# A change to a kernel

A Trainium2 kernel in Tile for eight cores. Each change is traced through the code before it is run; then its result is given, and at the end why.

## The inputs

From the reference program:

~~~python
kernel_name = 'mk_seq_postln_d1_jaxref_r8_bfee4a'
_drawn_inputs = setup_float32
def setup_float32(seed: int=0):
    np.random.seed(seed)
    _w = jnp.asarray
    def _L0_attn_setup():
        import jax, jax.numpy as jnp
        import numpy as np
        B, L, D, H = (2, 256, 128, 16)
        C = D // H
        SCALE = 1.0 / np.sqrt(D).astype(np.float32)
        key = jax.random.key(0)
        ks = jax.random.split(key, 5)
        return {'x': jax.random.normal(ks[0], (B, L, D), dtype=jnp.float32), 'w_qkv': jax.random.normal(ks[1], (3 * D, D), dtype=jnp.float32) * (1.0 / np.sqrt(D)), 'b_qkv': jax.random.normal(ks[2], (3 * D,), dtype=jnp.float32) * 0.02, 'w_o': jax.random.normal(ks[3], (D, D), dtype=jnp.float32) * (1.0 / np.sqrt(D)), 'b_o': jax.random.normal(ks[4], (D,), dtype=jnp.float32) * 0.02}
    _L0_attn_in = _L0_attn_setup()
    def _L0_ffn_setup():
        import jax, jax.numpy as jnp
        import numpy as np
        NUM_EXPERTS = 8
        N_EMBD = 128
        D_FF = 4 * N_EMBD
        B, S = (4, 256)
        key = jax.random.key(0)
        ks = jax.random.split(key, 6)
        x = jax.random.normal(ks[0], (B, S, N_EMBD), dtype=jnp.float32)
        gate_w = jax.random.normal(ks[1], (N_EMBD, NUM_EXPERTS), dtype=jnp.float32) * 0.02
        w1 = jax.random.normal(ks[2], (NUM_EXPERTS, N_EMBD, D_FF), dtype=jnp.float32) * 0.02
        b1 = jnp.zeros((NUM_EXPERTS, D_FF), dtype=jnp.float32)
        w2 = jax.random.normal(ks[3], (NUM_EXPERTS, D_FF, N_EMBD), dtype=jnp.float32) * 0.02
        b2 = jnp.zeros((NUM_EXPERTS, N_EMBD), dtype=jnp.float32)
        return {'x': x, 'gate_w': gate_w, 'w1': w1, 'b1': b1, 'w2': w2, 'b2': b2}
    _L0_ffn_in = _L0_ffn_setup()
    _d = {'L0_attn_x': _L0_attn_in['x'], 'L0_attn_w_qkv': _L0_attn_in['w_qkv'], 'L0_attn_b_qkv': _L0_attn_in['b_qkv'], 'L0_attn_w_o': _L0_attn_in['w_o'], 'L0_attn_b_o': _L0_attn_in['b_o'], 'L0_ffn_gate_w': _L0_ffn_in['gate_w'], 'L0_ffn_w1': _L0_ffn_in['w1'], 'L0_ffn_b1': _L0_ffn_in['b1'], 'L0_ffn_w2': _L0_ffn_in['w2'], 'L0_ffn_b2': _L0_ffn_in['b2']}
    _x0 = _d['L0_attn_x']
    _d['L0_attn_x'] = jax.random.normal(jax.random.fold_in(jax.random.key(0), 1), (8, 512, 128), dtype=_x0.dtype)
    del _x0
    return _d
def setup_float32(seed=0):
    import zlib
    import numpy as np
    out = dict(_drawn_inputs(seed))
    spreads = {'L0_ffn_b1': (0.0, 0.8), 'L0_ffn_b2': (0.0, 0.477)}
    factors = {'L0_attn_b_qkv': 4.89,
     'L0_attn_b_o': 5.421,
     'L0_ffn_gate_w': 3.068,
     'L0_ffn_w1': 6.179,
     'L0_ffn_w2': 5.617}
    for name, (base, spread) in spreads.items():
        noise = np.random.default_rng([zlib.crc32(name.encode()), seed]).standard_normal(out[name].shape)
        drawn = base * np.exp(spread * noise) if base else spread * noise
        out[name] = jnp.asarray(drawn.astype(out[name].dtype))
    for name, factor in factors.items():
        out[name] = (out[name] * factor).astype(out[name].dtype)
    return out
def setup_inputs():
    return {k: jnp.asarray(v).astype(jnp.bfloat16) for k, v in setup_float32(0).items()}
~~~

## The kernel

This version passes the check below.

~~~python
import numpy as np
import concourse.bass as bass
import concourse.tile as tile
from concourse import mybir
from concourse.libnrt import get_dma_mask_from_physical, PhysicalAddress, ArmIdentity
BF = mybir.dt.bfloat16
F16 = mybir.dt.float16
F32 = mybir.dt.float32
I32 = mybir.dt.int32
U32 = mybir.dt.uint32
AF = mybir.ActivationFunctionType
OP = mybir.AluOpType
AX = mybir.AxisListType
ET = mybir.EngineType
SCALE = float(1.0 / np.sqrt(128.0))
EPS = 1e-5
CAP = 96
NS = 3
CAPB = 64
SAFE = 36.0
def input_shard_spec():
    return {"L0_attn_x": (("core_a", "core_b", "hbm"), None, None)}
def phys_of(arm, logical):
    for k in range(128):
        a = ArmIdentity(arm.node_id_4 * 128 + k, n=512 if arm.node_id_4 else 128)
        if a.logical == logical:
            return k
    raise AssertionError
def kernel(tc, ins, outs):
    nc = tc.nc
    out = outs[0]
    x = ins["L0_attn_x"]
    wqkv, bqkv = ins["L0_attn_w_qkv"], ins["L0_attn_b_qkv"]
    wo, bo = ins["L0_attn_w_o"], ins["L0_attn_b_o"]
    gw, w1, b1, w2, b2 = (ins["L0_ffn_" + k] for k in ("gate_w", "w1", "b1", "w2", "b2"))
    ar = np.arange(128)
    cf = np.zeros((128, 3 * 128 + 4 + 8 + 8 + 8 + 4), np.float32)
    cf[:, 0:128] = np.eye(128)
    cf[:, 128:256] = ar[:, None] < ar[None, :]
    cf[:, 256:384] = (ar[:, None] // 8) == (ar[None, :] // 8)
    for i in range(4):
        cf[:, 384 + i] = ((ar // 8) % 4 == i)
    for e in range(8):
        cf[:, 388 + e] = ar + CAP * e
        cf[0, 396 + e] = CAP * e
        cf[0, 404 + e] = CAPB * e
    for b in range(4):
        cf[:, 412 + b] = ar + 128 * b
    cf_d = nc.inline_tensor(cf, name="constf")
    from contextlib import ExitStack
    with ExitStack() as st:
        P1 = st.enter_context(tc.tile_pool(name="p1", bufs=1))
        PW = st.enter_context(tc.tile_pool(name="pw", bufs=3))
        PP = st.enter_context(tc.tile_pool(name="pp", bufs=8))
        psS = st.enter_context(tc.tile_pool(name="psS", bufs=2, space=bass.MemoryType.PSUM))
        psN = st.enter_context(tc.tile_pool(name="psN", bufs=1, space=bass.MemoryType.PSUM))
        psM = st.enter_context(tc.tile_pool(name="psM", bufs=3, space=bass.MemoryType.PSUM))
        nc.scalar.preload_act_table_set("natural_log_exp_and_others")
        def T(shape, dt, name):
            return P1.tile(shape, dt, name=name)
        x_sb = T([128, 4, 128], BF, "x_sb")
        nc.sync.dma_start(out=x_sb[:], in_=x[0].rearrange("(p t) d -> p t d", p=128))
        wq_sb = T([128, 3, 128], BF, "wq_sb")
        nc.scalar.dma_start(out=wq_sb[:], in_=wqkv[:, :].rearrange("(t p) d -> p t d", p=128))
        bq_sb = T([128, 3], BF, "bq_sb")
        nc.sync.dma_start(out=bq_sb[:], in_=bqkv[:].rearrange("(t p) -> p t", p=128))
        cst = T([128, 416], F32, "cst")
        nc.sync.dma_start(out=cst[:], in_=cf_d[:, :])
        wo_sb = T([128, 128], BF, "wo_sb")
        nc.sync.dma_start(out=wo_sb[:], in_=wo[:, :])
        gw_sb = T([128, 8], BF, "gw_sb")
        nc.sync.dma_start(out=gw_sb[:], in_=gw[:, :])
        w1_sb = T([128, 8, 512], BF, "w1_sb")
        nc.sync.dma_start(out=w1_sb[:], in_=w1[:, :, :].rearrange("e p f -> p e f"))
        bo_sb = T([128, 1], BF, "bo_sb")
        nc.sync.dma_start(out=bo_sb[:], in_=bo[:].rearrange("(e o) -> e o", o=1))
        b1r = T([1, 8, 512], BF, "b1r")
        w2_sb = T([128, 8, 4, 128], BF, "w2_sb")
        b2_sb = T([8, 128], BF, "b2_sb")
        b2r = T([1, 8, 128], BF, "b2r")
        iof = T([128, 128], F32, "iof")
        idb = T([128, 128], BF, "idb")
        z32 = T([128, 512], BF, "z32")
        onz = T([128, 4, 32], BF, "onz")
        vz = T([128, 4, 4, 128], BF, "vz")
        nones = T([128, 128], BF, "nones")
        pones = T([1, 128], BF, "pones")
        mhalf = T([128, 1], F32, "mhalf")
        ebase = T([128, 8], F32, "ebase")
        onesb = T([128, 128], BF, "onesb")
        ones16 = T([128, 128], F16, "ones16")
        onr = T([128, 128], BF, "onr")
        iota8 = T([128, 8], U32, "iota8")
        iosl = T([128, 8 * CAP], F16, "iosl")
        land = T([128, 8, 4, 128], BF, "land")
        bqf = T([128, 3], F32, "bqf")
        def transp(dst, srcs, copy):
            ps = psM.tile([128, 512], BF, name="ps_t", tag="m")
            for n, s in enumerate(srcs):
                nc.tensor.transpose(ps[:, n * 128:(n + 1) * 128], s, idb[:])
            copy(dst, ps[:, 0:128 * len(srcs)])
        xT = T([128, 512], BF, "xT")
        wT = T([128, 384], BF, "wT")
        qT = T([128, 512], BF, "qT")
        kT = T([128, 512], BF, "kT")
        kTm = T([128, 4, 512], BF, "kTm")
        def proj(k):
            ps = psM.tile([128, 512], F32, name="ps_q", tag="m")
            nc.tensor.matmul(ps[:], lhsT=wT[:, k * 128:(k + 1) * 128], rhs=xT[:], start=True, stop=True)
            return ps
        with tc.manual_schedule(engines={ET.Activation, ET.PE, ET.DVE, ET.Pool}):
            nc.gpsimd.iota(iof[:], pattern=[[1, 128]], base=0, channel_multiplier=-1, allow_small_or_imprecise_dtypes=True)
            nc.vector.memset(z32[:], 0.0)
            nc.vector.tensor_scalar(idb[:], iof[:], 0.0, None, op0=OP.is_equal)
            warm = psS.tile([128, 2, 512], F32, name="S")
            for k in range(8):
                nc.tensor.matmul(warm[:, k % 2, :], lhsT=z32[:, 0:128], rhs=z32[:], start=True, stop=True)
            nc.gpsimd.memset(vz[:].rearrange("p a b c -> p (a b c)").bitcast(U32), 0)
            nc.gpsimd.tensor_copy(bqf[:], bq_sb[:])
            nc.vector.memset(onz[:], 0.0)
            for i in range(4):
                nc.vector.memset(onz[:, i, 8 * i:8 * i + 8], 1.0)
            nc.vector.memset(nones[:], -1.0 / 128)
            nc.vector.memset(pones[:], 1.0 / 128)
            nc.vector.memset(mhalf[:], -0.5)
            nc.vector.memset(ebase[:], float(np.e))
            nc.vector.memset(onesb[:], 1.0)
            nc.vector.memset(ones16[:], 1.0)
            nc.vector.memset(onr[:], 0.0)
            nc.vector.memset(onr[0:1, :], 1.0)
            nc.vector.memset(onr[32:33, :], 1.0)
            transp(xT[:], [x_sb[:, t, :] for t in range(4)], nc.vector.tensor_copy)
            transp(wT[:, 128:256], [wq_sb[:, 1, :]], nc.scalar.copy)
            transp(wT[:, 0:128], [wq_sb[:, 0, :]], nc.scalar.copy)
            psk = proj(1)
            psq = proj(0)
            nc.vector.tensor_scalar(kTm[:, 0, :], psk[:], bqf[:, 1:2], cst[:, 384:385], op0=OP.add, op1=OP.mult)
            nc.scalar.activation(qT[:], psq[:], AF.Identity, bias=bqf[:, 0:1])
            nc.scalar.activation(kT[:], psk[:], AF.Identity, bias=bqf[:, 1:2])
            transp(wT[:, 256:384], [wq_sb[:, 2, :]], nc.vector.tensor_copy)
        nc.sync.dma_start(out=b1r[:], in_=b1[:, :].rearrange("(o e) f -> o e f", o=1))
        nc.sync.dma_start(out=w2_sb[:], in_=w2[:, :, :].rearrange("e (c p) d -> p e c d", p=128))
        nc.sync.dma_start(out=b2_sb[:], in_=b2[:, :])
        nc.sync.dma_start(out=b2r[:], in_=b2[:, :].rearrange("(o e) d -> o e d", o=1))
        def keep_warm(n):
            ps = psM.tile([128, 512], F32, name="ps_d", tag="m")
            for k in range(n):
                nc.tensor.matmul(ps[:], lhsT=z32[:, 0:128], rhs=z32[:], start=True, stop=True)
        def v_proj():
            psv = psM.tile([128, 512], F32, name="ps_v", tag="m")
            for mc in range(4):
                sl = slice(mc * 128, (mc + 1) * 128)
                nc.tensor.matmul(psv[:, sl], lhsT=xT[:, sl], rhs=wT[:, 256:384], start=True, stop=True)
            for i in range(4):
                src = psv[:].rearrange("p (m j c) -> p m j c", m=4, j=4)[:, :, :, 8 * i:8 * i + 8]
                dst = vz[:, i].rearrange("p m (j c) -> p m j c", j=4)[:, :, :, 8 * i:8 * i + 8]
                nc.vector.tensor_copy(dst, src)
                if i < 3:
                    nc.vector.tensor_scalar(kTm[:, i + 1, :], kT[:], cst[:, 385 + i:386 + i], None, op0=OP.mult)
        WG = T([128, 136], BF, "WG")
        WGl = T([128, 8], BF, "WGl")
        XG = T([128, 136], BF, "XG")
        brow = T([128, 136], BF, "brow")
        csn = T([128, 8], F32, "csn")
        trib = T([128, 128], BF, "trib")
        blkb = T([128, 128], BF, "blkb")
        id16 = T([128, 128], F16, "id16")
        baser = T([128, 2, 8], BF, "baser")
        flag = T([128, 1], I32, "flag")
        fb = T([128, 1], F32, "fb")
        w1p = T([128, 8, 512], BF, "w1p")
        sq = T([128, 2, 512], BF, "sq")
        mm = T([128, 2], F32, "mm")
        bd = T([128, 1], F32, "bd")
        def pool_a():
            nc.gpsimd.memset(brow[:], 0.0)
            nc.gpsimd.tensor_scalar(XG[:, 0:128], cst[:, 0:128], 2.0, None, op0=OP.mult)
            nc.gpsimd.tensor_scalar(XG[:, 128:136], gw_sb[:], 2.0, None, op0=OP.mult)
            nc.gpsimd.iota(iota8[:], pattern=[[1, 8]], base=0, channel_multiplier=0, allow_small_or_imprecise_dtypes=True)
            nc.gpsimd.iota(iosl[:], pattern=[[1, 8 * CAP]], base=0, channel_multiplier=0, allow_small_or_imprecise_dtypes=True)
            nc.gpsimd.tensor_copy(trib[:], cst[:, 128:256])
            nc.gpsimd.tensor_copy(baser[:].rearrange("p a b -> p (a b)"), cst[:, 396:412])
            nc.gpsimd.tensor_copy(id16[:], cst[:, 0:128])
            nc.gpsimd.tensor_copy(blkb[:], cst[:, 256:384])
        def pool_b():
            nc.gpsimd.tensor_tensor(sq[:, 0, :], qT[:], qT[:], op=OP.mult)
            nc.gpsimd.tensor_tensor(sq[:, 1, :], kT[:], kT[:], op=OP.mult)
        def pool_c():
            nc.gpsimd.memset(land[:].rearrange("p a b c -> p (a b c)").bitcast(U32), 0)
        def derived_a():
            transp(WG[:, 0:128], [wo_sb[:]], nc.vector.tensor_copy)
            psg = psM.tile([128, 16], F32, name="ps_wg", tag="m")
            nc.tensor.matmul(psg[:, 0:8], lhsT=wo_sb[:], rhs=gw_sb[:], start=True, stop=True)
            nc.tensor.matmul(psg[:, 8:16], lhsT=onesb[:], rhs=gw_sb[:], start=True, stop=True)
            nc.vector.tensor_copy(WG[:, 128:136], psg[:, 0:8])
            nc.vector.tensor_tensor(WGl[:], psg[:, 0:8], WG[:, 128:136], op=OP.subtract)
            nc.vector.tensor_scalar(csn[:], psg[:, 8:16], -1.0, None, op0=OP.mult)
        def derived_b():
            psb = psM.tile([1, 136], F32, name="ps_br", tag="m")
            kw = dict(skip_group_check=True)
            nc.tensor.matmul(psb[:, 0:128], lhsT=bo_sb[:], rhs=idb[:], start=True, stop=False, **kw)
            nc.tensor.matmul(psb[:, 128:136], lhsT=bo_sb[:], rhs=gw_sb[:], start=False, stop=False, **kw)
            nc.tensor.matmul(psb[:, 128:136], lhsT=bq_sb[:, 2:3], rhs=WGl[:], start=False, stop=False, **kw)
            nc.tensor.matmul(psb[:], lhsT=bq_sb[:, 2:3], rhs=WG[:], start=False, stop=True, **kw)
            nc.vector.tensor_copy(brow[0:1, :], psb[:])
            nc.vector.tensor_tensor(brow[32:33, :], psb[:], brow[0:1, :], op=OP.subtract)
        def guard(n):
            ps = psM.tile([128, 512], F32, name="ps_bd", tag="m")
            nc.tensor.matmul(ps[:], lhsT=blkb[:], rhs=sq[:, n, :], start=True, stop=True)
            nc.vector.tensor_reduce(mm[:, n:n + 1], ps[:], axis=AX.X, op=OP.max)
            if n == 1:
                nc.vector.tensor_tensor(bd[:], mm[:, 0:1], mm[:, 1:2], op=OP.mult)
        def guard_flag():
            db = T([128, 128], BF, "db")
            nc.vector.tensor_scalar(db[:], idb[:], bd[:], None, op0=OP.mult)
            ps2 = psM.tile([128, 128], F32, name="ps_bd2", tag="m")
            nc.tensor.matmul(ps2[:], lhsT=onesb[:], rhs=db[:], start=True, stop=True)
            bm = T([128, 1], F32, "bm")
            nc.vector.tensor_reduce(bm[:], ps2[:], axis=AX.X, op=OP.max)
            nc.vector.tensor_scalar(fb[:], bm[:], (SAFE / SCALE) ** 2, None, op0=OP.is_gt)
        def fold_mm(e):
            ps = psM.tile([128, 512], F32, name="ps_w1", tag="m")
            nc.tensor.matmul(ps[:], lhsT=nones[:], rhs=w1_sb[:, e, :], start=True, stop=False)
            nc.tensor.matmul(ps[:], lhsT=pones[:], rhs=b1r[0:1, e, :], start=False, stop=True)
            return ps
        def fold_add(e, ps):
            nc.vector.tensor_tensor(w1p[:, e, :], ps[:], w1_sb[:, e, :], op=OP.add)
        headsT = T([128, 512], BF, "headsT")
        x1 = T([128, 5, 128], F32, "x1")
        x1b = T([128, 5, 128], BF, "x1b")
        pw_ = T([128, 5], F32, "pw_")
        oh = T([128, 5, 8], BF, "oh")
        yo = T([128, 4, 128], BF, "yo")
        perm = T([128, NS, 8 * CAP], BF, "perm")
        posT = T([128, NS * 128], F16, "posT")
        permB = T([128, 512], BF, "permB")
        permTB = T([128, 4, 128], BF, "permTB")
        xsB = T([128, 512], BF, "xsB")
        ysB = T([128, 4, 128], BF, "ysB")
        def qk(u):
            c, i, jp = u // 8, (u // 2) % 4, u % 2
            S = psS.tile([128, 2, 512], F32, name="S")
            for mc in range(4):
                for hh in range(2):
                    r = slice(32 * (2 * jp + hh), 32 * (2 * jp + hh) + 32)
                    nc.tensor.matmul(S[:, hh, mc * 128:(mc + 1) * 128], lhsT=kTm[r, i, mc * 128:(mc + 1) * 128],
                                     rhs=qT[r, c * 128:(c + 1) * 128], start=True, stop=True,
                                     tile_position=(32 * (2 * jp + hh), 0))
            pt = PP.tile([128, 2, 512], BF, name="pt")
            nc.scalar.activation(pt[:], S[:], AF.Exp, scale=SCALE)
            return pt
        def av(nd, i, pts):
            kw = dict(skip_group_check=True)
            for mc in range(4):
                for dn in range(2):
                    for j in range(4):
                        r = slice(32 * j, 32 * j + 32)
                        nc.tensor.matmul(nd[r, dn * 128:(dn + 1) * 128],
                                         lhsT=onz[:, i, :] if dn else vz[:, i, mc, r],
                                         rhs=pts[j // 2][:, j % 2, mc * 128:(mc + 1) * 128],
                                         start=(i == 0 and mc == 0 and dn == 0), stop=(i == 3 and mc == 3),
                                         tile_position=(0, 32 * j), **kw)
        def norm_rc(nd):
            rc = PW.tile([128, 128], F32, name="rc")
            nc.vector.reciprocal(rc[:], nd[:, 128:256])
            return rc
        def norm_mul(t, nd, rc):
            nc.vector.tensor_tensor(headsT[:, t * 128:(t + 1) * 128], nd[:, 0:128], rc[:], op=OP.mult)
        def z_mm(t, xt=None, ht=None):
            sl = slice(t * 128, (t + 1) * 128)
            xt = xT[:, sl] if xt is None else xt
            ht = headsT[:, sl] if ht is None else ht
            pz = psM.tile([128, 136], F32, name="ps_z", tag="m")
            kw = dict(skip_group_check=True)
            nc.tensor.matmul(pz[:], lhsT=xt, rhs=XG[:], start=True, stop=False, **kw)
            nc.tensor.matmul(pz[:], lhsT=onr[:], rhs=brow[:], start=False, stop=False, **kw)
            nc.tensor.matmul(pz[:, 128:136], lhsT=ht, rhs=WGl[:], start=False, stop=False, **kw)
            nc.tensor.matmul(pz[:], lhsT=ht, rhs=WG[:], start=False, stop=True, **kw)
            return pz
        def ln_stats(src, mv=None, rs=None):
            bs = PW.tile([128, 6], F32, name="bs")
            nc.vector.bn_stats(bs[:], src)
            mv = PW.tile([128, 2], F32, name="mv") if mv is None else mv
            nc.vector.bn_aggr(mv[:], bs[:])
            ve = PW.tile([128, 1], F32, name="ve")
            nc.vector.tensor_scalar(ve[:], mv[:, 1:2], EPS, None, op0=OP.add)
            rs = PW.tile([128, 1], F32, name="rs") if rs is None else rs
            nc.gpsimd.tensor_tensor(rs[:], ve[:], mhalf[:], op=OP.pow)
            return mv, rs
        def onehot(t, pz, mv):
            L = PW.tile([128, 8], F32, name="L")
            nc.vector.scalar_tensor_tensor(L[:], csn[:], mv[:, 0:1], pz[:, 128:136], op0=OP.mult, op1=OP.add)
            mx = PW.tile([128, 8], F32, name="mx")
            nc.vector.max(mx[:], L[:])
            ix = PW.tile([128, 8], U32, name="ix")
            nc.vector.max_index(ix[:], mx[:], L[:])
            nc.vector.tensor_tensor(oh[:, t, :], iota8[:], ix[:, 0:1].broadcast_to([128, 8]), op=OP.is_equal)
            return L, mx
        def x1_out(t, pz, mv, rs, which):
            dst = x1b if which == 0 else x1
            nc.vector.tensor_scalar(dst[:, t, :], pz[:, 0:128], mv[:, 0:1], rs[:], op0=OP.subtract, op1=OP.mult)
        def prob_pow(L, mx, rs):
            Ls = PW.tile([128, 8], F32, name="Ls")
            nc.vector.tensor_scalar(Ls[:], L[:], mx[:, 0:1], rs[:], op0=OP.subtract, op1=OP.mult)
            ex = PW.tile([128, 8], F32, name="ex")
            nc.gpsimd.tensor_tensor(ex[:], ebase[:], Ls[:], op=OP.pow)
            return ex
        def prob_sum(t, ex):
            sm = PW.tile([128, 1], F32, name="sm")
            nc.vector.reduce_sum(sm[:], ex[:], axis=AX.X)
            nc.vector.reciprocal(pw_[:, t:t + 1], sm[:])
        def post_dve(t, pz):
            mv, rs = ln_stats(pz[:, 0:128])
            L, mx = onehot(t, pz, mv)
            x1_out(t, pz, mv, rs, 0)
            x1_out(t, pz, mv, rs, 1)
            return prob_pow(L, mx, rs)
        def rank_mm(t):
            pk = psM.tile([128, 8], F32, name="ps_k", tag="m")
            nc.tensor.matmul(pk[:], lhsT=onr[:], rhs=baser[:, t // NS, :], start=True, stop=False)
            for tt in range(t % NS):
                nc.tensor.matmul(pk[:], lhsT=onesb[:], rhs=oh[:, tt, :], start=False, stop=False)
            nc.tensor.matmul(pk[:], lhsT=trib[:], rhs=oh[:, t, :], start=False, stop=True)
            return pk
        def rank_dve(t, pk):
            jk = PW.tile([128, 8], F32, name="jk")
            pos = PW.tile([128, 1], F32, name="pos")
            nc.vector.scalar_tensor_tensor(jk[:], pk[:], 1.0, oh[:, t, :], op0=OP.mult, op1=OP.mult, accum_out=pos[:])
            if t < NS:
                nc.vector.tensor_scalar(perm[:, t, :], iosl[:], pos[:], None, op0=OP.is_equal)
            else:
                nc.vector.tensor_scalar(permB[:], iosl[:, 0:512], pos[:], None, op0=OP.is_equal)
            dp = PW.tile([128, 128], F16, name="dp")
            nc.vector.tensor_scalar(dp[:], id16[:], pos[:], None, op0=OP.mult)
            return dp
        def pos_bc(t, dp):
            pp = psM.tile([128, 128], F32, name="ps_p", tag="m")
            nc.tensor.matmul(pp[:], lhsT=ones16[:], rhs=dp[:], start=True, stop=True)
            sl = slice(t * 128, (t + 1) * 128)
            nc.vector.tensor_copy(posT[:, sl], pp[:])
        def build_permT(es, sl):
            for e in es:
                nc.vector.tensor_scalar(permT[0:CAP, e, sl], posT[0:CAP, sl], cst[0:CAP, 388 + e:389 + e], None, op0=OP.is_equal)
        xs = T([128, 8 * CAP], BF, "xs")
        permT = T([128, 8, NS * 128], BF, "permT")
        H = 4 * CAP
        def gather_mm(h):
            ps = psM.tile([128, H], F32, name="ps_g", tag="m")
            for t in range(NS):
                nc.tensor.matmul(ps[:], lhsT=x1b[:, t, :], rhs=perm[:, t, h * H:(h + 1) * H],
                                 start=(t == 0), stop=(t == NS - 1))
            return ps
        def gather_ev(h, ps):
            nc.vector.tensor_scalar(xs[:, h * H:(h + 1) * H], ps[:], 1.0, None, op0=OP.add)
        def count_max(ts):
            ps = psM.tile([128, 8], F32, name="ps_c", tag="m")
            for t in ts:
                nc.tensor.matmul(ps[:], lhsT=onesb[:], rhs=oh[:, t, :], start=(t == ts[0]), stop=(t == ts[-1]))
            cm = PW.tile([128, 1], F32, name="cm")
            nc.vector.tensor_reduce(cm[:], ps[:], axis=AX.X, op=OP.max)
            return cm
        fb2 = T([128, 1], F32, "fb2")
        def overflow():
            cm = count_max(range(NS))
            nc.vector.tensor_scalar(fb2[:], cm[:], float(CAP), fb[:], op0=OP.is_gt, op1=OP.max)
        def overflow_b():
            cm = count_max([3])
            nc.vector.tensor_scalar(flag[:], cm[:], float(CAPB), fb2[:], op0=OP.is_gt, op1=OP.max)
        def gather_b():
            ps = psM.tile([128, 512], F32, name="ps_g", tag="m")
            nc.tensor.matmul(ps[:], lhsT=x1b[:, 3, :], rhs=permB[:], start=True, stop=True)
            for k in range(2):
                sl = slice(256 * k, 256 * k + 256)
                nc.vector.tensor_scalar(xsB[:, sl], ps[:, sl], 1.0, None, op0=OP.add)
        def permT_b(dp):
            pp = psM.tile([128, 128], F32, name="ps_p", tag="m")
            nc.tensor.matmul(pp[:], lhsT=ones16[:], rhs=dp[:], start=True, stop=True)
            for b in range(4):
                nc.vector.tensor_scalar(permTB[:, b, :], pp[:], cst[:, 412 + b:413 + b], None, op0=OP.is_equal)
        def ffn1_b(k):
            S = psS.tile([128, 2, 512], F32, name="S")
            for e in range(4):
                for c in range(4):
                    o = (e % 2) * 256 + c * 64
                    nc.tensor.matmul(S[:, e // 2, o:o + 64], lhsT=w1p[:, 4 * k + e, c * 128:(c + 1) * 128],
                                     rhs=xsB[:, (4 * k + e) * 64:(4 * k + e) * 64 + 64], start=True, stop=True)
            h = PP.tile([128, 2, 512], BF, name="pt")
            nc.scalar.activation(h[:], S[:], AF.Gelu)
            return h
        def ffn2_b(ps, k, h):
            for q in range(2):
                r = slice(64 * q, 64 * q + 64)
                nc.tensor.matmul(ps[r, :, :], lhsT=onesb[0:1, 0:64], rhs=b2r[0:1, 4 * k + q:4 * k + 4:2, :],
                                 start=True, stop=False, tile_position=(0, 64 * q), skip_group_check=True)
            for e in range(4):
                q = 64 * (e % 2)
                for c in range(4):
                    o = (e % 2) * 256 + c * 64
                    nc.tensor.matmul(ps[q:q + 64, e // 2, :], lhsT=h[:, e // 2, o:o + 64],
                                     rhs=w2_sb[:, 4 * k + e, c, :], start=False, stop=(c == 3),
                                     tile_position=(0, q), skip_group_check=True)
            nc.vector.tensor_copy(ysB[:, 2 * k:2 * k + 2, :], ps[:])
        def combine_b(ps):
            for b in range(4):
                nc.tensor.matmul(ps, lhsT=permTB[:, b, :], rhs=ysB[:, b, :], start=(b == 0), stop=(b == 3))
            nc.vector.scalar_tensor_tensor(acc3[:], ps, pw_[:, 3:4], x1[:, 3, :], op0=OP.mult, op1=OP.add)
        hs = T([128, 8, 4, CAP], BF, "hs")
        def ffn1_sparse(e2):
            S = psS.tile([128, 2, 512], F32, name="S")
            for k in range(2):
                e = 2 * e2 + k
                for c in range(4):
                    nc.tensor.matmul(S[:, k, c * CAP:(c + 1) * CAP], lhsT=w1p[:, e, c * 128:(c + 1) * 128],
                                     rhs=xs[:, e * CAP:(e + 1) * CAP], start=True, stop=True)
            nc.scalar.activation(hs[:, 2 * e2:2 * e2 + 2].rearrange("p a b c -> p a (b c)"), S[:, :, 0:4 * CAP], AF.Gelu)
        ysb = T([128, 8, 128], BF, "ysb")
        def ffn2_sparse_mm(ps, h, ks):
            if ks[0] == 0:
                nc.tensor.matmul(ps[0:CAP].rearrange("p a b -> p (a b)"), lhsT=onesb[0:1, 0:CAP],
                                 rhs=b2r[0:1, 4 * h:4 * h + 4, :].rearrange("p a b -> p (a b)"), start=True, stop=False,
                                 skip_group_check=True)
            for k in ks:
                e = 4 * h + k
                for c in range(4):
                    nc.tensor.matmul(ps[0:CAP, k, :], lhsT=hs[:, e, c, :], rhs=w2_sb[:, e, c, :],
                                     start=False, stop=(c == 3), skip_group_check=True)
        def ffn2_sparse_ev(ps, h, copy):
            copy(ysb[0:CAP, 4 * h:4 * h + 4, :], ps[0:CAP])
        def combine_ps():
            return psS.tile([128, 2, 512], F32, name="S")
        def combine_mm(t, ps):
            for e in range(8):
                nc.tensor.matmul(ps, lhsT=permT[0:CAP, e, t * 128:(t + 1) * 128], rhs=ysb[0:CAP, e, :],
                                 start=(e == 0), stop=(e == 7))
            return ps
        def combine_acc(t, ps):
            a = PW.tile([128, 128], F32, name="acc_s")
            nc.vector.scalar_tensor_tensor(a[:], ps, pw_[:, t:t + 1], x1[:, t, :], op0=OP.mult, op1=OP.add)
            return a
        def final_out(dst, a, mv, rs):
            nc.vector.tensor_scalar(dst, a[:], mv[:, 0:1], rs[:], op0=OP.subtract, op1=OP.mult)
        x1T = T([128, 128], BF, "x1T")
        def x1_transpose(t):
            ps = psM.tile([128, 128], BF, name="ps_xt", tag="m")
            nc.tensor.transpose(ps[:], x1b[:, t, :], idb[:])
            nc.vector.tensor_scalar(x1T[:], ps[:], 1.0, None, op0=OP.add)
        def ffn1_dense(e2):
            S = psS.tile([128, 2, 512], F32, name="S")
            for k in range(2):
                e = e2 * 2 + k
                for c in range(4):
                    nc.tensor.matmul(S[:, k, c * 128:(c + 1) * 128], lhsT=w1p[:, e, c * 128:(c + 1) * 128],
                                     rhs=x1T[:], start=True, stop=True)
            h = PP.tile([128, 2, 512], BF, name="pt")
            nc.scalar.activation(h[:], S[:], AF.Gelu)
            return h
        acc3 = T([128, 128], F32, "acc3")
        mv3 = T([128, 2], F32, "mv3")
        rs3 = T([128, 1], F32, "rs3")
        def dense_init(t):
            G = PW.tile([128, 8], F32, name="G")
            nc.vector.tensor_scalar(G[:], oh[:, t, :], pw_[:, t:t + 1], None, op0=OP.mult)
            psg = psM.tile([8, 128], F32, name="ps_gt", tag="m")
            nc.tensor.transpose(psg[:], G[:], cst[:, 0:128])
            GT = PW.tile([8, 128], BF, name="GT")
            nc.vector.tensor_copy(GT[:], psg[:])
            psb = psM.tile([128, 128], F32, name="ps_b", tag="m")
            nc.tensor.matmul(psb[:], lhsT=GT[:], rhs=b2_sb[:], start=True, stop=True)
            acc = acc3
            nc.vector.tensor_tensor(acc[:], psb[:], x1[:, t, :], op=OP.add)
            return G, acc
        def ffn2_dense_mm(e2, h):
            psy = psM.tile([128, 2, 128], F32, name="ps_y", tag="m")
            for k in range(2):
                for c in range(4):
                    nc.tensor.matmul(psy[:, k, :], lhsT=h[:, k, c * 128:(c + 1) * 128], rhs=w2_sb[:, 2 * e2 + k, c, :],
                                     start=(c == 0), stop=(c == 3))
            return psy
        def ffn2_dense_acc(e2, psy, G, acc):
            for k in range(2):
                e = 2 * e2 + k
                nc.vector.scalar_tensor_tensor(acc[:], psy[:, k, :], G[:, e:e + 1], acc[:], op0=OP.mult, op1=OP.add)
        def ffn2_dense(e2, h, G, acc):
            ffn2_dense_acc(e2, ffn2_dense_mm(e2, h), G, acc)
        def exact_tile(t):
            qf = T([128, 128], BF, "qf")
            nc.vector.tensor_copy(qf[:], qT[:, bass.ds(t * 128, 128)])
            xf = T([128, 128], BF, "xf")
            nc.vector.tensor_copy(xf[:], xT[:, bass.ds(t * 128, 128)])
            ph = psM.tile([128, 128], F32, name="ps_h", tag="m")
            for j in range(4):
                for i in range(4):
                    r = slice(32 * j, 32 * j + 32)
                    d0 = 32 * j + 8 * i
                    S = psS.tile([128, 2, 512], F32, name="S")
                    nc.tensor.matmul(S[:, 0, :], lhsT=qf[r, :], rhs=kTm[r, i, :], start=True, stop=True,
                                     tile_position=(32 * j, 0))
                    m = PW.tile([128, 1], F32, name="em")
                    nc.vector.reduce_max(m[:], S[:, 0, :], axis=AX.X)
                    nm = PW.tile([128, 1], F32, name="enm")
                    nc.vector.tensor_scalar(nm[:], m[:], -SCALE, None, op0=OP.mult)
                    pe = PP.tile([128, 2, 512], BF, name="pt")
                    dn = PW.tile([128, 1], F32, name="edn")
                    nc.scalar.activation(pe[:, 0, :], S[:, 0, :], AF.Exp, bias=nm[:], scale=SCALE, accum_out=dn[:])
                    rd = PW.tile([128, 1], F32, name="erd")
                    nc.vector.reciprocal(rd[:], dn[:])
                    nc.vector.tensor_scalar(pe[:, 0, :], pe[:, 0, :], rd[:], None, op0=OP.mult)
                    pst = psM.tile([128, 512], BF, name="ps_et", tag="m")
                    for mc in range(4):
                        nc.tensor.transpose(pst[:, mc * 128:(mc + 1) * 128], pe[:, 0, mc * 128:(mc + 1) * 128], idb[:])
                    nc.vector.tensor_copy(pe[:, 1, :], pst[:])
                    for mc in range(4):
                        nc.tensor.matmul(ph[:, d0:d0 + 8], lhsT=pe[:, 1, mc * 128:(mc + 1) * 128],
                                         rhs=vz[:, i, mc, d0:d0 + 8], start=(mc == 0), stop=(mc == 3))
            hb = PW.tile([128, 128], BF, name="hb")
            nc.vector.tensor_copy(hb[:], ph[:])
            hf = T([128, 128], BF, "hf")
            transp(hf[:], [hb[:]], nc.vector.tensor_copy)
            prob_sum(4, post_dve(4, z_mm(4, xf[:], hf[:])))
            x1_transpose(4)
            G, acc = dense_init(4)
            for e2 in range(4):
                ffn2_dense(e2, ffn1_dense(e2), G, acc)
            yt = T([128, 128], BF, "yt")
            ln_stats(acc[:], mv3, rs3)
            final_out(yt[:], acc, mv3, rs3)
            nc.vector.tensor_copy(yo[:, bass.ds(t, 1), :].rearrange("p o d -> p (o d)"), yt[:])
        def exact_all():
            with tc.For_i(0, 4, 1) as t:
                exact_tile(t)
        with tc.manual_schedule(engines={ET.Activation, ET.PE, ET.DVE, ET.Pool}):
            pts = {0: qk(0), 1: qk(1)}
            pool_a()
            v_proj()
            keep_warm(4)
            nds, ex, dp = {}, {}, {}
            def attn_qk(P):
                for u in (2 * P + 2, 2 * P + 3):
                    if u < 32:
                        pts[u] = qk(u)
            def attn_av(P):
                c, i = P // 4, P % 4
                if i == 0:
                    nds[c] = psN.tile([128, 512], F32, name="nd", tag="nd")
                av(nds[c], i, (pts.pop(2 * P), pts.pop(2 * P + 1)))
            folds = {1: (0, 1), 2: (2,), 3: (3, 4), 4: (5,), 6: (6,), 7: (7,)}
            for P in range(15):
                attn_qk(P)
                c, i = P // 4 - 1, P % 4
                if P == 0:
                    keep_warm(4)
                if i != 0 or P == 0:
                    if i == 1 and P > 1:
                        attn_av(P - 1)
                    attn_av(P)
                if i == 3:
                    norm_mul(P // 4, nds[P // 4], norm_rc(nds[P // 4]))
                if P == 0:
                    derived_a()
                if P == 2:
                    derived_b()
                if P in (9, 10):
                    guard(P - 9)
                if P == 13:
                    guard_flag()
                for e in folds.get(P, ()):
                    fold_add(e, fold_mm(e))
                if c >= 0 and i == 0:
                    ex[c] = post_dve(c, z_mm(c))
                    if c == 0:
                        pool_b()
                    if c == 1:
                        pool_c()
                if c >= 0 and i == 1:
                    dp[c] = rank_dve(c, rank_mm(c))
                if c >= 0 and i == 2:
                    pos_bc(c, dp[c])
                    prob_sum(c, ex[c])
                if P == 8:
                    build_permT(range(8), slice(0, 128))
                if P == 11:
                    build_permT(range(8), slice(128, 256))
                if P == 14:
                    overflow()
                    gather_ev(0, gather_mm(0))
                    g1 = gather_mm(1)
            attn_av(15)
            rc3 = norm_rc(nds[3])
            gather_ev(1, g1)
            norm_mul(3, nds[3], rc3)
            ffn1_sparse(0)
            ffn1_sparse(1)
            pz = z_mm(3)
            build_permT(range(0, 2), slice(256, 384))
            ffn1_sparse(2)
            mv, rs = ln_stats(pz[:, 0:128])
            L, mx = onehot(3, pz, mv)
            x1_out(3, pz, mv, rs, 0)
            ys0 = psM.tile([128, 4, 128], F32, name="ps_ys", tag="m")
            ffn2_sparse_mm(ys0, 0, (0, 1))
            dpB = rank_dve(3, rank_mm(3))
            ex3 = prob_pow(L, mx, rs)
            ffn1_sparse(3)
            gather_b()
            ffn2_sparse_mm(ys0, 0, (2, 3))
            hB = [ffn1_b(0)]
            permT_b(dpB)
            ffn2_sparse_ev(ys0, 0, nc.scalar.copy)
            hB.append(ffn1_b(1))
            x1_out(3, pz, mv, rs, 1)
            build_permT(range(2, 8), slice(256, 384))
            ys1 = psM.tile([128, 4, 128], F32, name="ps_ys", tag="m")
            ffn2_sparse_mm(ys1, 1, (0, 1, 2, 3))
            ffn2_sparse_ev(ys1, 1, nc.vector.tensor_copy)
            prob_sum(3, ex3)
            overflow_b()
            cb0 = combine_ps()
            ffn2_b(psN.tile([128, 2, 128], F32, name="ps_y3", tag="nd"), 0, hB[0])
            a0 = combine_acc(0, combine_mm(0, cb0[:, 0, 0:128]))
            f0 = ln_stats(a0[:])
            ffn2_b(psM.tile([128, 2, 128], F32, name="ps_y3", tag="m"), 1, hB[1])
            a1 = combine_acc(1, combine_mm(1, cb0[:, 1, 0:128]))
            f1 = ln_stats(a1[:])
            final_out(yo[:, 0, :], a0, *f0)
            cb1 = combine_ps()
            combine_b(cb1[:, 0, 0:128])
            ln_stats(acc3[:], mv3, rs3)
            final_out(yo[:, 1, :], a1, *f1)
            a2 = combine_acc(2, combine_mm(2, cb1[:, 1, 0:128]))
            f2 = ln_stats(a2[:])
            final_out(yo[:, 2, :], a2, *f2)
            rv = nc.values_load(flag[0:1, 0:1], min_val=0, max_val=1, skip_runtime_bounds_check_because="0 or 1 by is_gt")
            with tc.If(rv > 0, preferred_fallthrough_block=False):
                exact_all()
            final_out(yo[:, 3, :], acc3, mv3, rs3)
        with tc.collective(replica_groups=[list(range(8))], shared_outs=[land[:]], sems=1) as cc:
            (sem,) = cc.sems
            for arm in tc.SwitchCoreId([ET.Pool], n=128):
                rank = arm.logical % 8
                base = arm.logical - rank
                root = phys_of(arm, base)
                if rank != 0:
                    pa = PhysicalAddress.from_phys(root)
                    cc.remote_dma(land[:, rank], yo[:], remote_sem=sem, pid=pa.pnc, routing_id=pa.rid,
                                  dma_engine_mask=get_dma_mask_from_physical(int(arm) % 128, root))
                else:
                    cc.wait_entry_barrier(synchronizes=[land[:]])
                    inc = 0
                    for r in range(1, 8):
                        inc += bin(get_dma_mask_from_physical(phys_of(arm, base + r), int(arm) % 128)).count("1")
                    cc.wait_inc(sem, inc, acquire=[land[:]])
        ov = out[:, :, :].rearrange("r (p t) d -> p r t d", p=128)
        nc.sync.dma_start(out=ov[:, 0], in_=yo[:])
        nc.scalar.dma_start(out=ov[:, 1:8], in_=land[:, 1:8])
~~~

## The check

Each version is built for the chip and then run in the instruction-level simulator with its race detector on. The run must end, and the outputs must be finite and agree with the reference within bounds. A version can fail by a data race, a semaphore race, a deadlock, NaN or inf, wrong values, a read of memory that it has not written, or a refusal by the build. The simulator fills memory that was never written with NaN and refuses most reads of bytes that still belong to an earlier tile. Tile gives a tile its slot at its first write; tiles of one tag take their slots in the order in which the code first writes them, while other ready work may be reordered; a deadlock over slots is found when the kernel is built. The race detector takes semaphore waits and drains, with what follows from them, as order. Queue order serves between TensorE's matmuls and transposes, except in the row-tile case below; on another engine it does not order a compute instruction's write after an earlier compute instruction's read, whatever the distance. It also counts as data races, when nothing orders them, two engines on one PSUM bank and 32-partition quadrant, reads included; two matmuls from different row tiles of one tiling mode into one bank and quadrant; and two Pool instructions in which different Q7 cores both read or both write the same 16 partitions, the cores being counted from each operand's start partition. A wait on an engine's compute instruction covers its earlier compute instructions. Most reads of SBUF or PSUM bytes last written under another tensor's name are refused, padding included.

## Change 1, to the kernel above

~~~diff
--- before.py
+++ after.py
@@ -53,8 +53,8 @@
         PW = st.enter_context(tc.tile_pool(name="pw", bufs=3))
         PP = st.enter_context(tc.tile_pool(name="pp", bufs=8))
         psS = st.enter_context(tc.tile_pool(name="psS", bufs=2, space=bass.MemoryType.PSUM))
-        psN = st.enter_context(tc.tile_pool(name="psN", bufs=1, space=bass.MemoryType.PSUM))
-        psM = st.enter_context(tc.tile_pool(name="psM", bufs=3, space=bass.MemoryType.PSUM))
+        psN = st.enter_context(tc.tile_pool(name="psN", bufs=2, space=bass.MemoryType.PSUM))
+        psM = st.enter_context(tc.tile_pool(name="psM", bufs=2, space=bass.MemoryType.PSUM))
         nc.scalar.preload_act_table_set("natural_log_exp_and_others")
         def T(shape, dt, name):
             return P1.tile(shape, dt, name=name)
@@ -71,10 +71,12 @@
         gw_sb = T([128, 8], BF, "gw_sb")
         nc.sync.dma_start(out=gw_sb[:], in_=gw[:, :])
         w1_sb = T([128, 8, 512], BF, "w1_sb")
+        w10 = T([128, 8, 512], BF, "w10")
         nc.sync.dma_start(out=w1_sb[:], in_=w1[:, :, :].rearrange("e p f -> p e f"))
+        nc.sync.dma_start(out=w10[:], in_=w1[:, 0:1, :].rearrange("e o f -> o e f").broadcast_to([128, 8, 512]))
         bo_sb = T([128, 1], BF, "bo_sb")
         nc.sync.dma_start(out=bo_sb[:], in_=bo[:].rearrange("(e o) -> e o", o=1))
-        b1r = T([1, 8, 512], BF, "b1r")
+        w1p = T([128, 8, 512], BF, "w1p")
         w2_sb = T([128, 8, 4, 128], BF, "w2_sb")
         b2_sb = T([8, 128], BF, "b2_sb")
         b2r = T([1, 8, 128], BF, "b2r")
@@ -83,8 +85,6 @@
         z32 = T([128, 512], BF, "z32")
         onz = T([128, 4, 32], BF, "onz")
         vz = T([128, 4, 4, 128], BF, "vz")
-        nones = T([128, 128], BF, "nones")
-        pones = T([1, 128], BF, "pones")
         mhalf = T([128, 1], F32, "mhalf")
         ebase = T([128, 8], F32, "ebase")
         onesb = T([128, 128], BF, "onesb")
@@ -99,6 +99,7 @@
             for n, s in enumerate(srcs):
                 nc.tensor.transpose(ps[:, n * 128:(n + 1) * 128], s, idb[:])
             copy(dst, ps[:, 0:128 * len(srcs)])
+        x1b = T([128, 5, 128], BF, "x1b")
         xT = T([128, 512], BF, "xT")
         wT = T([128, 384], BF, "wT")
         qT = T([128, 512], BF, "qT")
@@ -120,12 +121,11 @@
             nc.vector.memset(onz[:], 0.0)
             for i in range(4):
                 nc.vector.memset(onz[:, i, 8 * i:8 * i + 8], 1.0)
-            nc.vector.memset(nones[:], -1.0 / 128)
-            nc.vector.memset(pones[:], 1.0 / 128)
             nc.vector.memset(mhalf[:], -0.5)
             nc.vector.memset(ebase[:], float(np.e))
             nc.vector.memset(onesb[:], 1.0)
             nc.vector.memset(ones16[:], 1.0)
+            nc.vector.memset(x1b[:, :, 0:1], 1.0)
             nc.vector.memset(onr[:], 0.0)
             nc.vector.memset(onr[0:1, :], 1.0)
             nc.vector.memset(onr[32:33, :], 1.0)
@@ -138,7 +138,6 @@
             nc.scalar.activation(qT[:], psq[:], AF.Identity, bias=bqf[:, 0:1])
             nc.scalar.activation(kT[:], psk[:], AF.Identity, bias=bqf[:, 1:2])
             transp(wT[:, 256:384], [wq_sb[:, 2, :]], nc.vector.tensor_copy)
-        nc.sync.dma_start(out=b1r[:], in_=b1[:, :].rearrange("(o e) f -> o e f", o=1))
         nc.sync.dma_start(out=w2_sb[:], in_=w2[:, :, :].rearrange("e (c p) d -> p e c d", p=128))
         nc.sync.dma_start(out=b2_sb[:], in_=b2[:, :])
         nc.sync.dma_start(out=b2r[:], in_=b2[:, :].rearrange("(o e) d -> o e d", o=1))
@@ -168,10 +167,13 @@
         baser = T([128, 2, 8], BF, "baser")
         flag = T([128, 1], I32, "flag")
         fb = T([128, 1], F32, "fb")
-        w1p = T([128, 8, 512], BF, "w1p")
         sq = T([128, 2, 512], BF, "sq")
         mm = T([128, 2], F32, "mm")
         bd = T([128, 1], F32, "bd")
+        def pool_w1():
+            for e in range(8):
+                nc.gpsimd.tensor_tensor(w1p[:, e, :], w1_sb[:, e, :], w10[:, e, :], op=OP.subtract)
+            nc.sync.dma_start(out=w1p[0:1], in_=b1[:, :].rearrange("(o e) f -> o e f", o=1))
         def pool_a():
             nc.gpsimd.memset(brow[:], 0.0)
             nc.gpsimd.tensor_scalar(XG[:, 0:128], cst[:, 0:128], 2.0, None, op0=OP.mult)
@@ -182,6 +184,7 @@
             nc.gpsimd.tensor_copy(baser[:].rearrange("p a b -> p (a b)"), cst[:, 396:412])
             nc.gpsimd.tensor_copy(id16[:], cst[:, 0:128])
             nc.gpsimd.tensor_copy(blkb[:], cst[:, 256:384])
+            pool_w1()
         def pool_b():
             nc.gpsimd.tensor_tensor(sq[:, 0, :], qT[:], qT[:], op=OP.mult)
             nc.gpsimd.tensor_tensor(sq[:, 1, :], kT[:], kT[:], op=OP.mult)
@@ -218,16 +221,8 @@
             bm = T([128, 1], F32, "bm")
             nc.vector.tensor_reduce(bm[:], ps2[:], axis=AX.X, op=OP.max)
             nc.vector.tensor_scalar(fb[:], bm[:], (SAFE / SCALE) ** 2, None, op0=OP.is_gt)
-        def fold_mm(e):
-            ps = psM.tile([128, 512], F32, name="ps_w1", tag="m")
-            nc.tensor.matmul(ps[:], lhsT=nones[:], rhs=w1_sb[:, e, :], start=True, stop=False)
-            nc.tensor.matmul(ps[:], lhsT=pones[:], rhs=b1r[0:1, e, :], start=False, stop=True)
-            return ps
-        def fold_add(e, ps):
-            nc.vector.tensor_tensor(w1p[:, e, :], ps[:], w1_sb[:, e, :], op=OP.add)
         headsT = T([128, 512], BF, "headsT")
         x1 = T([128, 5, 128], F32, "x1")
-        x1b = T([128, 5, 128], BF, "x1b")
         pw_ = T([128, 5], F32, "pw_")
         oh = T([128, 5, 8], BF, "oh")
         yo = T([128, 4, 128], BF, "yo")
@@ -297,8 +292,8 @@
             nc.vector.tensor_tensor(oh[:, t, :], iota8[:], ix[:, 0:1].broadcast_to([128, 8]), op=OP.is_equal)
             return L, mx
         def x1_out(t, pz, mv, rs, which):
-            dst = x1b if which == 0 else x1
-            nc.vector.tensor_scalar(dst[:, t, :], pz[:, 0:128], mv[:, 0:1], rs[:], op0=OP.subtract, op1=OP.mult)
+            dst, lo = (x1b, 1) if which == 0 else (x1, 0)
+            nc.vector.tensor_scalar(dst[:, t, lo:128], pz[:, lo:128], mv[:, 0:1], rs[:], op0=OP.subtract, op1=OP.mult)
         def prob_pow(L, mx, rs):
             Ls = PW.tile([128, 8], F32, name="Ls")
             nc.vector.tensor_scalar(Ls[:], L[:], mx[:, 0:1], rs[:], op0=OP.subtract, op1=OP.mult)
@@ -351,7 +346,7 @@
                                  start=(t == 0), stop=(t == NS - 1))
             return ps
         def gather_ev(h, ps):
-            nc.vector.tensor_scalar(xs[:, h * H:(h + 1) * H], ps[:], 1.0, None, op0=OP.add)
+            nc.vector.tensor_copy(xs[:, h * H:(h + 1) * H], ps[:])
         def count_max(ts):
             ps = psM.tile([128, 8], F32, name="ps_c", tag="m")
             for t in ts:
@@ -371,7 +366,7 @@
             nc.tensor.matmul(ps[:], lhsT=x1b[:, 3, :], rhs=permB[:], start=True, stop=True)
             for k in range(2):
                 sl = slice(256 * k, 256 * k + 256)
-                nc.vector.tensor_scalar(xsB[:, sl], ps[:, sl], 1.0, None, op0=OP.add)
+                nc.vector.tensor_copy(xsB[:, sl], ps[:, sl])
         def permT_b(dp):
             pp = psM.tile([128, 128], F32, name="ps_p", tag="m")
             nc.tensor.matmul(pp[:], lhsT=ones16[:], rhs=dp[:], start=True, stop=True)
@@ -443,7 +438,7 @@
         def x1_transpose(t):
             ps = psM.tile([128, 128], BF, name="ps_xt", tag="m")
             nc.tensor.transpose(ps[:], x1b[:, t, :], idb[:])
-            nc.vector.tensor_scalar(x1T[:], ps[:], 1.0, None, op0=OP.add)
+            nc.vector.tensor_copy(x1T[:], ps[:])
         def ffn1_dense(e2):
             S = psS.tile([128, 2, 512], F32, name="S")
             for k in range(2):
@@ -534,56 +529,50 @@
             v_proj()
             keep_warm(4)
             nds, ex, dp = {}, {}, {}
-            def attn_qk(P):
-                for u in (2 * P + 2, 2 * P + 3):
-                    if u < 32:
-                        pts[u] = qk(u)
+            def attn_qk(u):
+                if u < 32:
+                    pts[u] = qk(u)
             def attn_av(P):
                 c, i = P // 4, P % 4
                 if i == 0:
                     nds[c] = psN.tile([128, 512], F32, name="nd", tag="nd")
                 av(nds[c], i, (pts.pop(2 * P), pts.pop(2 * P + 1)))
-            folds = {1: (0, 1), 2: (2,), 3: (3, 4), 4: (5,), 6: (6,), 7: (7,)}
             for P in range(15):
-                attn_qk(P)
                 c, i = P // 4 - 1, P % 4
+                attn_qk(2 * P + 2)
                 if P == 0:
                     keep_warm(4)
-                if i != 0 or P == 0:
-                    if i == 1 and P > 1:
-                        attn_av(P - 1)
-                    attn_av(P)
-                if i == 3:
-                    norm_mul(P // 4, nds[P // 4], norm_rc(nds[P // 4]))
-                if P == 0:
-                    derived_a()
                 if P == 2:
                     derived_b()
                 if P in (9, 10):
                     guard(P - 9)
                 if P == 13:
                     guard_flag()
-                for e in folds.get(P, ()):
-                    fold_add(e, fold_mm(e))
+                if c >= 0 and i == 2:
+                    dp[c] = rank_dve(c, rank_mm(c))
+                    prob_sum(c, ex[c])
+                if c >= 0 and i == 3:
+                    pos_bc(c, dp[c])
+                if P in (1, 3, 4, 5, 7, 8, 11, 12):
+                    keep_warm(1)
+                attn_qk(2 * P + 3)
+                attn_av(P)
+                if P == 0:
+                    derived_a()
+                if i == 3:
+                    norm_mul(P // 4, nds[P // 4], norm_rc(nds[P // 4]))
                 if c >= 0 and i == 0:
                     ex[c] = post_dve(c, z_mm(c))
                     if c == 0:
                         pool_b()
                     if c == 1:
                         pool_c()
-                if c >= 0 and i == 1:
-                    dp[c] = rank_dve(c, rank_mm(c))
-                if c >= 0 and i == 2:
-                    pos_bc(c, dp[c])
-                    prob_sum(c, ex[c])
-                if P == 8:
-                    build_permT(range(8), slice(0, 128))
-                if P == 11:
-                    build_permT(range(8), slice(128, 256))
-                if P == 14:
-                    overflow()
-                    gather_ev(0, gather_mm(0))
-                    g1 = gather_mm(1)
+                if P in (9, 13):
+                    build_permT(range(8), slice(128 * c - 128, 128 * c))
+            pos_bc(2, dp[2])
+            overflow()
+            gather_ev(0, gather_mm(0))
+            g1 = gather_mm(1)
             attn_av(15)
             rc3 = norm_rc(nds[3])
             gather_ev(1, g1)
@@ -596,7 +585,7 @@
             mv, rs = ln_stats(pz[:, 0:128])
             L, mx = onehot(3, pz, mv)
             x1_out(3, pz, mv, rs, 0)
-            ys0 = psM.tile([128, 4, 128], F32, name="ps_ys", tag="m")
+            ys0 = psN.tile([128, 4, 128], F32, name="ps_ys", tag="nd")
             ffn2_sparse_mm(ys0, 0, (0, 1))
             dpB = rank_dve(3, rank_mm(3))
             ex3 = prob_pow(L, mx, rs)
@@ -609,13 +598,13 @@
             hB.append(ffn1_b(1))
             x1_out(3, pz, mv, rs, 1)
             build_permT(range(2, 8), slice(256, 384))
-            ys1 = psM.tile([128, 4, 128], F32, name="ps_ys", tag="m")
+            ys1 = psN.tile([128, 4, 128], F32, name="ps_ys", tag="nd")
             ffn2_sparse_mm(ys1, 1, (0, 1, 2, 3))
             ffn2_sparse_ev(ys1, 1, nc.vector.tensor_copy)
             prob_sum(3, ex3)
             overflow_b()
             cb0 = combine_ps()
-            ffn2_b(psN.tile([128, 2, 128], F32, name="ps_y3", tag="nd"), 0, hB[0])
+            ffn2_b(psM.tile([128, 2, 128], F32, name="ps_y3", tag="m"), 0, hB[0])
             a0 = combine_acc(0, combine_mm(0, cb0[:, 0, 0:128]))
             f0 = ln_stats(a0[:])
             ffn2_b(psM.tile([128, 2, 128], F32, name="ps_y3", tag="m"), 1, hB[1])
~~~

### Trace

1. The diff in order.
- Pools: psN goes from 1 to 2 slots, psM from 3 to 2.
- New `w10` [128,8,512] with a broadcast load; `b1r` goes; `w1p` and `x1b` are declared earlier; `nones` and `pones` and their memsets go; a memset of `x1b[:, :, 0:1]` to 1.0 comes in.
- The `b1r` load goes. New `pool_w1`: eight Pool subtracts into `w1p`, then an SP load of b1 into `w1p[0:1]`; called at the end of `pool_a`.
- `fold_mm` and `fold_add` go.
- `x1_out` writes columns 1..127 for `x1b`.
- `gather_ev`, `gather_b` and `x1_transpose` lose their +1.
- The attention loop is reordered: one `attn_qk` per half trip, `keep_warm(1)`, moved rank, pos and permT steps, gathers after the loop.
- `ys0` and `ys1` move to tag "nd"; the first `ps_y3` moves to "m".

2. PSUM space. An S tile is 2x512 fp32 = 4 KiB, two banks; two slots take 4 banks. psN takes 2 and psM 2, so 8 of 8. Every nd and m tile is at most 2 KiB, one bank each. It fits exactly.

3. SBUF space. `w10` adds 8x512x2 = 8192 bytes per partition. `b1r` had the same row length and reserved it on all partitions; `nones` and `pones` also go. The total falls.

4. Is the new algebra the same function? Before: (x+1)·(w − mean + b1/128), with the sum of x zero after the norm, gives x·w + b1. Now row 0 of the weights is b1 and column 0 of the tokens is 1; the rest is the sum over d≥1 of x_d(w_d − w_0). Since the sum of x_d over d≥1 is −x_0, that equals x·w over all d. The result is x·w + b1, identical up to rounding. The rounding of w_d − w_0 to bf16 is of the old scale times about 1.4, while x is no longer rounded as x+1. No large error appears.

5. Does every user see the pair? `gather_mm` contracts tokens of `x1b` with one-hot `perm`, so row 0 of `xs` is exactly 1 for a filled slot and 0 for an empty one. An empty slot yields a finite row that no `permT` column selects. `gather_b` does the same with `permB`. The dense path transposes `x1b[:, 4, :]`, and the memset covers all five t, so `x1T` row 0 is 1. The residual uses `x1`, still written over 0:128.

6. Operand rules of `x1_out`. The output starts 2 bytes into a bf16 row and the PSUM read 4 bytes into an fp32 row. The Trainium skill's SBUF page allows any start that is a multiple of the element size. Both conform. The column memset and these writes are disjoint, and the memset is in the earlier block; readers of whole rows get dependencies on both.

7. `w10`: who writes it? `w1[:, 0:1, :].rearrange("e o f -> o e f")` is [1,8,512], broadcast to [128,8,512]: every partition e-row holds w1[e,0,:]. The step-0 dimension is on the source, which may repeat. Pool then reads `w1_sb` and `w10` after both loads, by Tile's tracking.

8. `w1p[0:1]` is written twice: by Pool (zero, w_0 − w_0) and by the SP load. Could the load land first? It is traced after the eight Pool writes, so Tile records the write-after-write and SP waits on Pool; `ffn1_sparse` reads follow both. SP is outside the manual engine set and the DMA depends only on earlier traced Pool work; the w2 and b2 loads are traced before it. All Pool operands start at partition 0, so each core keeps its own 16 partitions. All are SBUF.

9. Can two m slots deadlock? First block: `psk` and `psq` are both live, two slots; the next tile, `ps_t` for wT[256:384], is traced after the kT activation frees `psk`. In the loop, `pk`, `pp`, `pz`, `ps_bd`, `ps_d` are each read, or finished, before the next but one. `g1` is held over `attn_av(15)`, which takes no m tile. `pz` of tile 3 is held until `x1_out(3, ..., 1)`; meanwhile `ps_k`, `ps_g`, `ps_p` come one at a time in the other slot, each consumed before the next. With `ys0` still on m this would have been three live, but it is now on nd. In `exact_tile`, `ph` plus one `ps_et` is two. Each wanted slot is freed by an instruction traced earlier, so in-order engines form no cycle.

10. Nd slots: `nds[0]` at P=0, `nds[1]` at P=4, `nds[2]` at P=8 after the P=3 norm, `nds[3]` at P=12 after the P=7 norm. `ys0` replaces `nds[2]`, normed at P=11; `ys1` replaces `nds[3]`, normed before `ffn1_sparse(0)`. DVE reading one accumulator while PE writes the next touches separate banks.

11. Loop by hand. P=0: pts 0,1 exist; qk(2), qk(3), then av pops 0,1. `kTm[:, 1..3]` are written in `v_proj`, before qk(2). P=7: c=0, i=3: `pos_bc(0)` after `rank_dve(0)` at P=6. P=9: c=1, slice(0,128), posT ready. P=13: c=2, slice(128,256), `pos_bc(1)` done at P=11. P=14: qk(30), qk(31), `rank_dve(2)`, `prob_sum(2)`, av(14). After the loop comes `pos_bc(2)`, and the last slice 256:384 is built after it. `overflow` uses `fb` from P=13. av(15) pops 30 and 31. At most four "pt" tiles wait, of eight. The PW tiles `dp` and `ex` are held two or three trips with one new one per four.

12. `derived_a` at P=0 and `derived_b` at P=2 still precede `z_mm(0)` at P=4; `pool_a` filled `XG` and `brow` before. Pool's eight subtracts delay `pool_b` and the pow steps, which only costs time. `guard` at P=9 and 10 waits on `sq`.

13. Bank and accumulation of moved tiles. `ys0` starts with a 512-column bias matmul over partitions 0..95, then adds; reads cover 0:96 only. The first `ps_y3` on m starts each 64-partition half with its own bias matmul, column tiles in disjoint quadrants, one row position. DVE's read follows all of it.

14. No fault was found. The riskiest new access is the SP write to `w1p[0:1]` over Pool's output, closed by being traced after `nc.gpsimd.tensor_tensor(w1p[:, e, :], ...)` and before every matmul that reads `w1p`. Next is the tighter m tag, closed by moving `ys0` and `ys1` to "nd". The forecast is a pass, with residual doubt over an unseen builder limit on the broadcast load.

Verdict before the run: it passes the check (chance of passing: 85 in 100).

### Result

The version passed the check.

## Why change 1 passed

A near version read memory that it had not written, or went out of bounds:

~~~text
concourse.bass_interp.WorkerFailure: Worker process crashed during simulation: 1 (exit code 1), 2 (exit code 1), 3 (exit code 1), 4 (exit code 1), 5 (exit code 1), 6 (exit code 1), 7 (exit code 1), 8 (exit code 1)
Worker 1 raised RuntimeError: Attempt to read data for sbuf tensor posT_230 (id: 59) accessed memory that's uninitialized
(The other workers' errors are in this exception's `raised`, and on stderr.)
~~~

From that version to this one:

~~~diff
--- before.py
+++ after.py
@@ -569,5 +569,5 @@
                         pool_c()
                 if P in (9, 13):
-                    build_permT(range(8), slice(128 * c, 128 * c + 128))
+                    build_permT(range(8), slice(128 * c - 128, 128 * c))
             pos_bc(2, dp[2])
             overflow()
~~~

The version holds because each `build_permT` call reads a part of `posT` that is already written. With `c = P // 4 - 1`, `rank_dve(c, ...)` now runs at i = 2 and `pos_bc(c, dp[c])` at i = 3. So `pos_bc(0)` comes at P = 7 and `pos_bc(1)` at P = 11. Tile 2 would need P = 15, but the loop ends at 14, hence the `pos_bc(2, dp[2])` after it.

The calls sit at P = 9 (c = 1) and P = 13 (c = 2), one tile behind: `slice(128 * c - 128, 128 * c)` gives 0:128, then 128:256. The last part, 256:384, is built after the loop.

The near version used `slice(128 * c, 128 * c + 128)`. At P = 9 it read 128:256, two trips before `pos_bc(1)`; at P = 13 it read 256:384 before `pos_bc(2)`. The message names `posT_230` as uninitialized. It gives no columns, but the only differing line makes the P = 9 read the likely first one. The rule, that unwritten memory may as a rule not be read, comes from the message and the stated check. Tile's tracking cannot help: no earlier write exists to wait for.

On a chip. No chip run of this version is shown, and a pass in the simulator leaves that open.

The trace in hindsight. Step 11 decided it: it ran P = 0, 7, 9, 13 and 14 by hand, noted `pos_bc(1)` at P = 11, and placed each `pos_bc` before the slice that reads it.

Step 11 is also false in one place: "`dp` and `ex` are held two or three trips". `ex[c]` is made at i = 0 and used at i = 2, two trips; `dp[c]` is made at i = 2 and used at i = 3, one trip, and `dp[2]` goes from P = 14 to just after the loop. With three slots the conclusion stands.

The other counts recompute: eight PSUM banks, at most four waiting `pt` tiles, and the nd slot order.

The pass settles step 14's doubt about a builder limit on the broadcast load, and step 9's freedom from a slot deadlock.

To carry over. When a loop's stages are moved to later trips, recompute for each reader which tile index its slice names at that trip, and check that the writer of that slice has already run, the last tile past the loop's end included.
